# A change to a kernel

A Trainium2 kernel in Tile. Each change is traced through the code before it is run; then its result is given, and at the end why.

## The inputs

From the reference program:

~~~python
kernel_name = 'mk_recurrent_d1_jaxref_r8_9c4b99'
~~~

The reference program's inputs, by name, type and shape:

~~~text
L0_attn_u: float32 [2, 1024, 512]
L0_attn_Lambda_ri: float32 [64, 2]
L0_attn_p_ri: float32 [64, 2]
L0_attn_q_ri: float32 [64, 2]
L0_attn_Vc_ri: float32 [64, 64, 2]
L0_attn_Ct_ri: float32 [1, 64, 2]
L0_attn_Bp: float32 [64, 1]
L0_attn_D: float32 [1]
L0_attn_log_step: float32 [1]
L0_ffn_w1: float32 [1376, 512]
L0_ffn_w3: float32 [1376, 512]
L0_ffn_w2: float32 [512, 1376]
L0_ffn_lora_A1: float32 [16, 512]
L0_ffn_lora_B1: float32 [1376, 16]
L0_ffn_lora_A3: float32 [16, 512]
L0_ffn_lora_B3: float32 [1376, 16]
L0_ffn_lora_A2: float32 [16, 1376]
L0_ffn_lora_B2: float32 [512, 16]
~~~

## The kernel

This version passes the check below. Parts that the changes do not touch are left out, as marked.

~~~python
import heapq
import itertools
import math
from collections import deque
from contextlib import ExitStack
import concourse.bass as bass
import concourse.tile as tile
from concourse import mybir
from concourse.masks import make_identity, make_upper_triangular
from concourse._compat import with_exitstack
F32 = mybir.dt.float32
I32 = mybir.dt.int32
AF = mybir.ActivationFunctionType
ALU = mybir.AluOpType
P = 128
DIM = 512
NDC = DIM // P
NST = 64
HID = 1376
NHC = (HID + P - 1) // P
R = 16
LORA_SCALE = 32.0 / 16.0
EPS = 1e-5
TB = 512
NTT = TB // P
NPAIR = NHC // 2
LAST = 2 * NPAIR
LASTR = HID - LAST * P
HALF = DIM // 2
JW = 2 * P
LSPLIT = 6 * P
A_AT = {1: 0, 2: 1, 3: 6, 4: 2, 5: 3, 6: 4, 7: 5}
B_AT = {1: 0, 2: 1, 3: 2, 4: 6, 5: 3, 6: 4, 7: 5}
PLACES = ((1, 0), (6, 3), (2, 4), (7, 5), (5, 6), (3, 9), (4, 13))
SOON = ((1, 0), (6, 3), (2, 4), (7, 5), (5, 6), (3, 9), (4, 11))
def newton_rsqrt(nc, pool, v, shape):
    y = pool.tile(shape, F32, tag="rs_y", name="rs_y")
    t = pool.tile(shape, F32, tag="rs_t", name="rs_t")
    nc.vector.tensor_scalar(
        y.bitcast(I32), v.bitcast(I32), -0.5, float(0x5F3759DF), ALU.mult, ALU.add
    )
    for _ in range(3):
        nc.vector.tensor_tensor(t, y, y, ALU.mult)
        nc.vector.scalar_tensor_tensor(t, t, -0.5, v, ALU.mult, ALU.mult)
        nc.vector.scalar_tensor_tensor(y, t, 1.5, y, ALU.add, ALU.mult)
    return y
def exp_neg(nc, pool, x, times):
    magic = 1.5 * 2.0**23
    n = pool.tile([P, 1], F32, tag="ex_n", name="ex_n")
    nx = pool.tile([P, 1], F32, tag="ex_x", name="ex_x")
    r = pool.tile([P, 1], F32, tag="ex_r", name="ex_r")
    p = pool.tile([P, 1], F32, tag="ex_p", name="ex_p")
    two_n = pool.tile([P, 1], I32, tag="ex_2n", name="ex_2n")
# ... lines 54 to 74 left out
    out = pool.tile([P, 1], F32, tag="ex_out", name="ex_out")
# ... lines 76 to 101 left out
):
    nc = tc.nc
    NB = x.shape[0] // TB
    NSB = NB // 2
    NJ = TB // JW
# ... lines 107 to 111 left out
    const = ctx.enter_context(tc.tile_pool(name="const", bufs=1))
    dram = ctx.enter_context(
        tc.tile_pool(name="dram", bufs=1, space=bass.MemoryType.DRAM)
    )
    small = ctx.enter_context(tc.tile_pool(name="small", bufs=2))
    psum = ctx.enter_context(
        tc.tile_pool(name="psum", bufs=1, space=bass.MemoryType.PSUM)
    )
    banks = {"x": 2, "y": 2, "w": 2, "aux": 2}
    def bank(tag):
        return psum.tile([P, 512], F32, tag=tag, name=tag, bufs=banks[tag])
    def aux():
        return bank("aux")
    g_dram = dram.tile([NSB * NJ, P, NHC, 2, JW], F32, name="g_dram")
    b12_dram = dram.tile([P, NSB, 2, TB], F32, name="b12_dram")
    i12_dram = dram.tile([P, 3, TB], F32, name="i12_dram")
    UNITS, HOLD = 2 * NSB * NJ, NSB * NJ
    o_dram = dram.tile([HOLD, 2, P, DIM], F32, name="o_dram")
    ident = const.tile([P, P], F32, name="ident")
    tri = const.tile([P, P], F32, name="tri")
    conv = const.tile([P, DIM], F32, name="conv")
    xpool = ctx.enter_context(tc.tile_pool(name="xpool", bufs=1))
    wpool = ctx.enter_context(tc.tile_pool(name="wpool", bufs=2))
    xr = xpool.tile([P, 3, NSB, 2, TB], F32, name="xr")
    tin = ctx.enter_context(ExitStack())
    tinpool = tin.enter_context(tc.tile_pool(name="tinpool", bufs=1, side="right"))
    up = ctx.enter_context(ExitStack())
    upool = up.enter_context(tc.tile_pool(name="upool", bufs=1))
    xt = upool.tile([P, 4, NSB, 2, TB], F32, name="xt")
    t_in = {
        i: tinpool.tile([P, 7, TB], F32, name=f"t_in{i}") for i in (6, 7, 4)
    }
    b12 = [
        upool.tile([P, 2, TB], F32, tag=tag, name=f"b12_{sb}")
        for sb, tag in enumerate(("u3_one", "u3_three"))
    ]
    def value(tag="s"):
        return upool.tile([P, TB], F32, tag=tag, name=tag, bufs={"s": 10, "c": 4}[tag])
    events, now = [], [0.0]
    def at(place, what):
        heapq.heappush(events, (place, next(count), what))
    def after(delay, what):
        at(now[0] + delay, what)
    count = itertools.count()
    def load_x(b):
        room = (None, None, t_in[4], t_in[6])[b]
        tiles = []
        for tt in range(NTT):
            t = value() if room is None else room[:, tt, :]
            nc.sync.dma_start(out=t, in_=x[bass.ds(b * TB + tt * P, P), :])
            tiles.append(t)
        return tiles
    norms, sums_of_x = {}, {}
    def norm_tile(*blocks):
        mv = small.tile([P, len(blocks) * NTT, 2], F32, tag="mv", name="mv")
        for n, b in enumerate(blocks):
            norms[b] = mv[:, n * NTT : (n + 1) * NTT, :]
        return mv
    def norm_stats(b, tiles):
        for tt in tiles:
            stats = small.tile([P, 6], F32, tag="stats", name="stats")
            nc.vector.bn_stats(stats, x_in[b][tt])
            nc.vector.bn_aggr(norms[b][:, tt, :], stats)
    def act_sums(b, tt):
        if tt == 0:
            sums_of_x[b] = small.tile([P, 3, NTT], F32, tag="act_sums", name="act_sums")
        nc.scalar.activation(
            value("c"), x_in[b][tt], AF.Copy, accum_out=sums_of_x[b][:, 0, tt : tt + 1]
        )
    def act_means(b):
        sums = sums_of_x[b]
        nc.gpsimd.tensor_scalar(sums[:, 1, :], sums[:, 0, :], -1.0 / DIM, None, mult)
        nc.gpsimd.tensor_scalar(norms[b][:, :, 0], sums[:, 0, :], 1.0 / DIM, None, mult)
    def act_squares(b, tt):
        one = slice(tt, tt + 1)
        nc.scalar.activation(
            value("c"),
            x_in[b][tt],
            AF.Square,
            bias=sums_of_x[b][:, 1, one],
            accum_out=sums_of_x[b][:, 2, one],
        )
    def act_variances(b):
        nc.gpsimd.tensor_scalar(
            norms[b][:, :, 1], sums_of_x[b][:, 2, :], 1.0 / DIM, None, mult
        )
    def norm_root(mv, *blocks):
        n = len(blocks) * NTT
        veps = small.tile([P, n], F32, tag="veps", name="veps")
        nc.vector.tensor_scalar(veps, mv[:, :, 1], EPS, None, add)
        rstd = newton_rsqrt(nc, small, veps, [P, n])
        shift = small.tile([P, n], F32, tag="shift", name="shift")
        nc.vector.scalar_tensor_tensor(shift, mv[:, :, 0], -1.0, rstd, mult, mult)
        for n, b in enumerate(blocks):
            norms[b] = [t[:, n * NTT : (n + 1) * NTT] for t in (rstd, shift)]
    def normalize(b, on_act=(0, 2)):
        rstd, shift = norms[b]
        for tt, t in enumerate(x_in[b]):
            one = slice(tt, tt + 1)
            if tt in on_act:
                nc.scalar.activation(
                    t, t, AF.Identity, bias=shift[:, one], scale=rstd[:, one]
                )
            else:
                nc.gpsimd.tensor_scalar(t, t, rstd[:, one], shift[:, one], mult, add)
    def transpose(b, tiles, tag="aux"):
        sb, low = divmod(b, 2)
        for tt in tiles:
            ps = bank(tag)
            for dc in range(NDC):
                nc.tensor.transpose(
                    ps[:, dc * P : (dc + 1) * P],
                    x_in[b][tt][:, dc * P : (dc + 1) * P],
                    ident,
                )
            at_ = slice(tt * P, (tt + 1) * P)
            halves = ps.rearrange("p (c k t) -> p c k t", c=2, k=2)
            if low == 0:
                nc.scalar.copy(xr[:, 0:2, sb, :, at_], halves)
            else:
                nc.scalar.copy(b12[sb][:, :, at_], halves[:, 0])
                nc.scalar.copy(xr[:, 2, sb, :, at_], halves[:, 1])
    def outer_token_sum(sb, name):
        b11, b21, b22 = (xr[:, i, sb] for i in range(3))
        t = [xt[:, i, sb] for i in range(4)]
        one, other = {
            1: (b12[sb], b11),
            2: (t[2], b11),
            3: (b22, b12[sb]),
            4: (b21, t[1]),
        }[name]
        nc.vector.tensor_tensor(t[name - 1], one, other, add if name == 2 else sub)
    def spill():
        for sb in range(NSB):
            nc.sync.dma_start(out=b12_dram[:, sb], in_=b12[sb])
        nc.sync.dma_start(out=i12_dram, in_=xr[:, :, 1, 0, :])
    def inner_token_sum(name, raw):
        src, lo, n = (xr, 0, 3) if raw else (xt, 3, 4)
        to = {i: t[:, lo : lo + n, :] for i, t in t_in.items()}
        b11, b21, b12_, b22 = (src[:, :, s, k, :] for s in range(2) for k in range(2))
        if name == 3:
            nc.vector.tensor_tensor(to[7], b22, b12_, sub)
        elif name == 2:
            nc.vector.tensor_tensor(to[6], to[7], b11, add)
        elif name == 4:
            nc.vector.tensor_tensor(to[4], b21, to[6], sub)
        else:
            nc.vector.tensor_tensor(b12_, b12_, b11, sub)
    def token_operand(i, j):
        n = B_AT[i]
        if j in t_in:
            return t_in[j][:, n, :]
        s, k = {1: (0, 0), 2: (0, 1), 5: (1, 0), 3: (1, 1)}[j]
        return (xr[:, n] if n < 3 else xt[:, n - 3])[:, s, k, :]
    lora = {}
    def lora_tiles():
        lora["d"] = const.tile([P, DIM], F32, tag="lo_d", name="lo_d")
        lora["h"] = const.tile([P, LSPLIT], F32, tag="lo_h", name="lo_h")
    def load_lora(srcs, queue, halves):
        for half in halves:
            lo, hi = ((0, LSPLIT), (LSPLIT, HID))[half]
            for i, (d, h) in enumerate(srcs):
                rows = slice(32 * (len(srcs) * half + i), 32 * (len(srcs) * half + i) + R)
                queue.dma_start(out=lora["d"][rows, :], in_=d)
                queue.dma_start(out=lora["h"][rows, : hi - lo], in_=h[:, lo:hi])
    def lora_factors(group, n, lo, width):
        half = int(lo >= LSPLIT)
        rows = slice(32 * (n * half + group), 32 * (n * half + group) + R)
        lo -= half * LSPLIT
        return lora["d"][rows, :], lora["h"][rows, lo : lo + width]
    def lora_product(ps, v, dc, lo, n, start=True):
        d, h = lora_factors(v, 2, lo, n)
        nc.tensor.matmul(
            ps,
            lhsT=d[:, dc * P : (dc + 1) * P],
            rhs=h,
            start=start,
            stop=True,
            skip_group_check=True,
        )
    def merge(to, ps):
        nc.vector.scalar_tensor_tensor(to, ps, LORA_SCALE, to, mult, add)
    def load_pair(c):
        w = wpool.tile([P, 8, 2, 2, P], F32, tag="w", name="w")
        for v, src in enumerate((w1T, w3T)):
            for half in range(2):
                slot = (1, 2, 0, 3)[2 * v + half]
                rows = src[half * HALF : (half + 1) * HALF, 2 * c * P : 2 * (c + 1) * P]
                nc.sync.dma_start(
                    out=w[:, slot].rearrange("p k m h -> p k (m h)"),
                    in_=rows.rearrange("(k p) h -> p k h", p=P),
                )
        return w
    def merge_pair(c, w, half, tag="aux"):
        ps = [bank(tag), bank(tag)]
        for k in range(2):
            for v in range(2):
                n = slice(k * 2 * P, (k + 1) * 2 * P)
                lora_product(ps[v][:, n], v, 2 * half + k, 2 * c * P, 2 * P, k == 0)
        for v in range(2):
            to = w[:, (1, 2, 0, 3)[2 * v + half]].rearrange("p k m h -> p (k m h)")
            after(1.6 + v, lambda to=to, v=v: merge(to, ps[v]))
    def outer_weight_sums(w, names):
        a21, a11, a12, a22, s1, s2, s3, s4_ = (
            w[:, i].rearrange("p k m h -> p (k m h)") for i in range(8)
        )
        sums = {1: (s1, a21, a22, add), 2: (s2, a22, s3, sub), 3: (s3, a11, a21, sub)}
        sums[4] = (s4_, a12, s2, sub)
        for name in names:
            nc.vector.tensor_tensor(*sums[name])
    def inner_weight_sum(w, s, name):
        a11, a12, a21, a22 = (w[:, 1:, k, m, :] for m in range(2) for k in range(2))
        j = {1: 5, 2: 6, 3: 7, 4: 3}[name]
        s[j] = upool.tile([P, 7, P], F32, tag=f"s{j}", name=f"s{j}")
        first, second, op = {
            1: (a21, a22, add),
            2: (s.get(5), a11, sub),
            3: (a11, a21, sub),
            4: (a12, s.get(6), sub),
        }[name]
        nc.vector.tensor_tensor(s[j], first, second, op)
    def weight_operand(w, s, i, j):
        n = A_AT[i]
        if j in (1, 2, 4):
            k, m = {1: (0, 0), 2: (1, 0), 4: (1, 1)}[j]
            return w[:, 1 + n, k, m, :]
        return s[j][:, n, :]
    def load_last():
        both = const.tile([P, 2, 2 * NDC * LASTR], F32, tag="w2b", name="last")
        w, s = (
            both[:, i].rearrange("p (a b h) -> p a b h", a=n, h=LASTR)
            for i, n in enumerate((2, 4))
        )
        for v, src in enumerate((w1T, w3T)):
            nc.sync.dma_start(
                out=w[:, v], in_=src[:, LAST * P :].rearrange("(dc p) h -> p dc h", p=P)
            )
        return w, s
    def lora_last():
        ps = [bank("y"), bank("y")]
        for dc in range(NDC):
            for v in range(2):
                lora_product(
                    ps[v][:, dc * LASTR : (dc + 1) * LASTR], v, dc, LAST * P, LASTR
                )
        return ps
    def merge_last(w, ps, v):
        merge(w[:, v].rearrange("p c h -> p (c h)"), ps[v][:, : NDC * LASTR])
    def last_operands(w, s):
        return [w[:, 0, :2], w[:, 0, 2:], w[:, 1, 2:], *(s[:, i] for i in range(4))]
    def last_sums(w, s):
        a11, a12, a21, a22 = (w[:, v, 2 * k : 2 * k + 2] for v in range(2) for k in range(2))
        nc.gpsimd.tensor_tensor(s[:, 2], a11, a21, sub)
        nc.gpsimd.tensor_tensor(s[:, 1], a22, s[:, 2], sub)
        nc.gpsimd.tensor_tensor(s[:, 0], a21, a22, add)
        nc.gpsimd.tensor_tensor(s[:, 3], a12, s[:, 1], sub)
    w2 = {}
    def load_w2():
        lora_tiles()
        load_lora(((b2T, a2),), nc.sync, (0, 1))
        w2["a"] = wpool.tile([P, 8, DIM], F32, tag="w", name="w2_a")
        w2["b"] = const.tile([P, 3, DIM], F32, tag="w2b", name="w2_b")
        nc.sync.dma_start(
            out=w2["a"], in_=w2T[: 8 * P, :].rearrange("(c p) d -> p c d", p=P)
        )
        nc.sync.dma_start(
            out=w2["b"][:, :2], in_=w2T[8 * P : LAST * P, :].rearrange("(c p) d -> p c d", p=P)
        )
        nc.sync.dma_start(out=w2["b"][:LASTR, 2], in_=w2T[LAST * P :, :])
    def w2_chunk(fc):
        return w2["a"][:, fc] if fc < 8 else w2["b"][: P if fc < LAST else LASTR, fc - 8]
    def merge_down(*chunks):
        made = []
        for fc in chunks:
            rows = P if fc < LAST else LASTR
            ps = aux()[:rows, :]
            d, h = lora_factors(0, 1, fc * P, rows)
            nc.tensor.matmul(ps, lhsT=h, rhs=d, start=True, stop=True)
            made.append((w2_chunk(fc), ps))
        for n, m in enumerate(made):
            after(1.6 + n, lambda m=m: merge(*m))
    s4 = {}
    def s4_tile(shape, name):
        return work.tile(shape, F32, name=name, bufs=1)
    def s4_loads():
        par = s4["par"] = s4_tile([P, 10], "par")
        nc.sync.dma_start(out=par, in_=s4_par)
        vc = s4["vc"] = s4_tile([NST, 2, 2, NST], "vc")
        for half in range(2):
            nc.sync.dma_start(out=vc[:, :, half, :], in_=vcT)
        bp_sb = s4["bp"] = s4_tile([NST, 1], "bp_sb")
        nc.sync.dma_start(out=bp_sb, in_=bp)
# ... lines 404 to 410 left out
    def pause(n):
        for _ in range(n):
            yield
    def s4_room():
        return room["w"][:, 5 * DIM :]
    def s4_resolvent():
# ... lines 417 to 420 left out
        den = const.tile([P, DIM], F32, tag="lo_d", name="den")
# ... lines 422 to 443 left out
        for c in range(2):
            nc.tensor.matmul(
                pb[:, c : c + 1],
                lhsT=s4["vc"][:, c, :, :].rearrange("m h n -> m (h n)"),
                rhs=s4["bp"],
                start=True,
                stop=True,
            )
        yield from pause(3)
# ... lines 453 to 479 left out
    def s4_roots():
        hcol = s4["hcol"]
        edft = s4["edft"] = s4_room().rearrange("p (a c j) -> p a c j", a=3, c=NDC)
        nc.sync.dma_start(out=edft[:, :2], in_=dft)
        ps = aux()
        for lc in range(NDC):
            nc.tensor.matmul(
                ps[:, lc * 8 : (lc + 1) * 8],
                lhsT=s4["res"][:, lc * P : (lc + 1) * P],
                rhs=s4["wv"].rearrange("p v c -> p (v c)"),
                start=True,
                stop=True,
            )
        yield from pause(3)
        k = s4_tile([P, NDC, 8], "k")
        nc.vector.tensor_copy(k.rearrange("p c v -> p (c v)"), ps[:, : NDC * 8])
        yield
        k00r, k00i, k01r, k01i, k10r, k10i, k11r, k11i = (k[:, :, i] for i in range(8))
        cos, sin, cos_l, sin_l = (hcol[:, i, :] for i in range(4))
        def op(name, a, b, o):
            t = s4_tile([P, NDC], name)
            nc.vector.tensor_tensor(t, a, b, o)
            yield
            return t
# ... lines 504 to 509 left out
        ni = yield from op("ni", k10i, cos, mul)
        d2 = yield from op("d2", (yield from op("t0", dr, dr, mul)), (yield from op("t1", di, di, mul)), add)
        nc.vector.reciprocal(d2, d2)
        yield
# ... lines 514 to 526 left out
        for lc in range(NDC):
            e_r, e_i = edft[:, 0, lc, :], edft[:, 1, lc, :]
            a_r, a_i = ar[:, lc : lc + 1], ai[:, lc : lc + 1]
            for i, (f, g, o) in enumerate(((a_i, a_r, add), (a_r, a_i, sub))):
                tz = s4_tile([P, P], "tz")
                nc.vector.tensor_scalar(tz, e_i, f, None, mul)
# ... lines 533 to 537 left out
    def s4_matrix():
# ... lines 539 to 542 left out
        im = lambda lc, sign: ((sign, zr, 1, lc), (sign, zi, 0, lc))
        for n, terms in enumerate((re(0), re(2), (*re(1), *re(3)), (*im(1, 1), *im(3, 0)))):
            for sign, ps in enumerate(banks_):
                mine = [t for t in terms if t[0] == sign]
                for i, (_, z, e, lc) in enumerate(mine):
                    nc.tensor.matmul(
                        ps[:, n * P : (n + 1) * P],
                        lhsT=z[:, lc, :],
                        rhs=edft[:, e, lc, :],
                        start=i == 0,
                        stop=i == len(mine) - 1,
                    )
            yield
        yield from pause(3)
        plus, minus = banks_
        f = s4["res"]
        nc.vector.tensor_copy(f, minus)
        yield
        nc.vector.tensor_tensor(f, plus, f, sub)
        yield
        nc.vector.tensor_tensor(conv[:, :P], f[:, :P], f[:, P : 2 * P], add)
        yield
        nc.vector.tensor_tensor(conv[:, P : 2 * P], f[:, :P], f[:, P : 2 * P], sub)
        yield
        nc.vector.tensor_tensor(conv[:, 2 * P :], conv[:, : 2 * P], f[:, 2 * P :], sub)
        yield
        nc.vector.tensor_tensor(conv[:, : 2 * P], conv[:, : 2 * P], f[:, 2 * P :], add)
        yield
        nc.vector.tensor_tensor(conv[:, :P], conv[:, :P], tri, mult)
        yield
        nc.vector.scalar_tensor_tensor(
            conv[:, :P], ident, s4["par"][:, 9:10], conv[:, :P], mult, add
        )
        yield
    def product(ps, pairs, first):
        for i, (lhsT, rhs) in enumerate(pairs):
            nc.tensor.matmul(
                ps,
                lhsT=lhsT,
                rhs=rhs,
                start=first and i == 0,
                stop=i == len(pairs) - 1,
                skip_group_check=True,
            )
    class Chain:
        def __init__(self, pairs, rows, keep, got, late=0):
            self.pairs, self.rows, self.keep, self.got = pairs, rows, keep, got
            self.late = late
        def snapshot(self, o):
            t = self.keep(o)[: self.rows, :]
            nc.scalar.copy(t, self.x)
            return t
        def total(self, o, t):
            nc.vector.tensor_tensor(t, t, self.y, add)
            self.got(o, t)
        def step(self, i):
            rows = self.rows
            if i == 1:
                self.x = bank("x")[:rows, :]
            elif i == 7:
                self.y = bank("y")[:rows, :]
            to = self.w if i == 2 else self.y if i in (7, 4) else self.x
            product(to, self.pairs(i), i in (1, 7))
            if i == 1:
                self.w = bank("w")[:rows, :]
                nc.scalar.copy(self.w, self.x)
            elif i == 2:
                after(1.2 + self.late, lambda: self.got(11, self.w))
            elif i == 6:
                self.s2 = self.snapshot(21)
            elif i == 5:
                s4_ = self.snapshot(22)
                after(2.1 + self.late, lambda: self.total(22, s4_))
            elif i == 3:
                after(1.2 + self.late, lambda: self.got(12, self.x))
            elif i == 4:
                after(1.2 + self.late, lambda: self.total(21, self.s2))
    def store_g(g, rows, chunk, sb, low):
        nc.sync.dma_start(
            out=g_dram[sb * NJ : (sb + 1) * NJ, :rows, chunk, low, :].rearrange(
                "j p t -> p j t"
            ),
            in_=g.rearrange("p (j t) -> p j t", j=NJ),
        )
    class Gate:
        def __init__(self, rows, chunk, sb):
            self.rows, self.chunk, self.sb, self.c = rows, chunk, sb, {}
        def put(self, o, c, src=None):
            if o < 20:
                after(1.4, lambda: self.silu(o, c, src))
            else:
                self.c[o] = c
                self.pair_up()
        def silu(self, o, c, src):
            nc.scalar.activation(c, c if src is None else src, AF.Silu)
            self.c[o] = c
            self.pair_up()
        def pair_up(self):
            for low, (one, three) in enumerate(((11, 21), (12, 22))):
                if one in self.c and three in self.c:
                    g, act = self.c.pop(three), self.c.pop(one)
                    nc.gpsimd.tensor_tensor(g, act, g, mult)
                    store_g(g, self.rows, self.chunk, self.sb, low)
    def last_chain(ab, sb):
        a, gate = ab, Gate(LASTR, LAST, sb)
        def pairs(i):
            n = B_AT[i]
            b = xr[:, n, sb] if n < 3 else xt[:, n - 3, sb]
            return [(a[A_AT[i]][:, k, :], b[:, k, :]) for k in range(2)]
        def got(o, c):
            if o < 20:
                gate.put(o, value("c")[:LASTR, :], c)
            else:
                gate.put(o, c)
        return Chain(pairs, LASTR, lambda o: value(), got, 1)
    def pair_chains(c, w, s, order):
        st = {}
        def at(name, o):
            key, n = (name + "_one", o - 11) if o < 20 else (name + "_three", o - 21)
            if key not in st:
                st[key] = upool.tile(
                    [P, 2, TB], F32, tag=key, name=key, bufs=2 if key == "ua_three" else 1
                )
            return st[key][:, n, :]
        def plus(o, to, a, b):
            (nc.vector if o < 20 else nc.gpsimd).tensor_tensor(to, a, b, add)
        def chain(j):
            gate = (
                Gate(P, 2 * c + (j in (5, 4)), int(j in (5, 3))) if j in (2, 5, 3, 4) else None
            )
            early3 = j == 3 and order.index(3) < order.index(5)
            if early3:
                st["early3"] = (gate, {})
            def pairs(i):
                return [(weight_operand(w, s, i, j), token_operand(i, j))]
            def keep(o):
                if j == 1 or j == 7 and o > 20:
                    return at("ua" if j == 1 else "u3", o)
                return value()
            def got(o, m):
                ua = at("ua", o)
                if j == 1:
                    if o < 20:
                        nc.scalar.copy(ua, m)
                elif j == 6:
                    plus(o, ua, ua, m)
                elif j == 7:
                    plus(o, at("u3", o), ua, m)
                elif early3:
                    held = st["early3"][1]
                    held[o] = m
                    if o < 20:
                        held[o] = value("c")
                        nc.scalar.copy(held[o], m)
                else:
                    if j == 5:
                        plus(o, ua, ua, m)
                    t = value("c") if o < 20 else m
                    plus(o, t, ua if j in (2, 3) else at("u3", o), m)
                    gate.put(o, t)
                    if j == 5 and "early3" in st:
                        g3, held = st["early3"]
                        plus(o, held[o], held[o], ua)
                        g3.put(o, held[o])
            return Chain(pairs, P, keep, got)
        return [chain(j) for j in order]
    def conv_product(lhs, sb, tok, tag):
        y = bank(tag)
        for sc in range(NDC):
            nc.tensor.matmul(
                y[:, sc * P :],
                lhsT=lhs[sc // 2][:, sb, sc % 2, tok],
                rhs=conv[:, : DIM - sc * P],
                start=(sc == 0),
                stop=(sc == NDC - 1),
            )
        return y
    def add_chain(n, ch, places=PLACES):
        made = []
        def step(i):
            if not made:
                made.append(ch())
            made[0].step(i)
        for i, p in places:
            at(7 * n + p, lambda i=i: step(i))
    x_in = {0: load_x(0)}
    warm = const.tile([P, 1], F32, name="warm")
    nc.gpsimd.memset(warm, 0.0)
    make_identity(nc, ident)
    lora_tiles()
    factors = (a1, b1T), (a3, b3T)
    load_lora(factors, nc.scalar, (1,))
    nc.scalar.activation(warm, warm, AF.Silu)
    load_lora(factors, nc.scalar, (0,))
    x_in[1] = load_x(1)
    make_upper_triangular(nc, tri, 1.0, diag=True)
    w_last, s_last = load_last()
    w_pair, s_pair = {0: load_pair(0)}, {c: {} for c in range(NPAIR)}
    x_in[2], x_in[3] = load_x(2), load_x(3)
    w_pair[1] = load_pair(1)
    for ps in (bank("w"), bank("w")):
        for n in range(12):
            nc.tensor.matmul(
                ps[:, n % 4 * P : (n % 4 + 1) * P],
                lhsT=ident,
                rhs=ident,
                start=n == 0,
                stop=True,
                skip_group_check=True,
            )
    ps_last = lora_last()
    mv = norm_tile(0)
    norm_stats(0, range(NTT))
    norm_root(mv, 0)
    normalize(0)
    transpose(0, range(NTT))
    mv = norm_tile(1)
    norm_stats(1, range(2))
    merge_last(w_last, ps_last, 0)
    norm_stats(1, range(2, NTT))
    norm_root(mv, 1)
    merge_last(w_last, ps_last, 1)
    mv_late = norm_tile(2, 3)
    ab_last = last_operands(w_last, s_last)
    def pair_chain(c, n):
        def make():
            if c not in pairs_made:
                pairs_made[c] = pair_chains(c, w_pair[c], s_pair[c], orders[c])
            return pairs_made[c][n]
        return make
    pairs_made, orders = {}, {}
    for c in range(NPAIR):
        orders[c] = (1, 2, 6, 7, 5, 3, 4)
    orders[0] = (1, 2, 3, 6, 7, 5, 4)
    orders[NPAIR - 1] = (1, 2, 6, 7, 4, 5, 3)
    soon = dict(SOON)
    add_chain(
        0,
        lambda: last_chain(ab_last, 0),
        ((1, -11), (2, -8), (7, -0.4), (6, 1.6), (5, 5.6), (3, 8.6), (4, 11.6)),
    )
    add_chain(
        0,
        pair_chain(0, 0),
        ((1, -2.8), (2, -1.8), (7, 3.6), (6, 4.6), (5, 7.6), (3, 10.6), (4, 13.6)),
    )
    add_chain(0, pair_chain(0, 1), ((1, 12.5), (2, 15), (6, 16), (7, 17), (5, 19), (3, 22.5), (4, 24.5)))
    add_chain(3, lambda: last_chain(ab_last, 1), SOON)
    for n in range(2, 7):
        add_chain(n + 2, pair_chain(0, n), SOON if n < 6 else PLACES)
    for c in range(1, NPAIR):
        for n in range(7):
            hurry = (c, n) in ((NPAIR - 2, 6), (NPAIR - 1, 4))
            add_chain(2 + 7 * c + n, pair_chain(c, n), SOON if hurry else PLACES)
    at(-10, lambda: normalize(1))
    at(-9.9, lambda: last_sums(w_last, s_last))
    at(-9, lambda: merge_pair(0, w_pair[0], 0))
    at(-3.8, lambda: merge_pair(0, w_pair[0], 1))
    for i in range(2):
        at(-6 + i, lambda i=i: transpose(1, range(2 * i, 2 * i + 2), "y"))
    for n, name in enumerate((3, 2, 1)):
        at((-1.9, -1.5, -1)[n], lambda name=name: outer_token_sum(0, name))
        at(-0.6 + 0.3 * n, lambda name=name: outer_weight_sums(w_pair[0], (name,)))
    at(0.4, lambda: outer_token_sum(0, 4))
    at(0.8, lambda: outer_weight_sums(w_pair[0], (4,)))
    for tt in range(NTT):
        at(-6 + 0.8 * tt, lambda tt=tt: norm_stats(2, (tt,)))
        at(-1.4 + 0.1 * tt, lambda tt=tt: act_sums(3, tt))
        at(-0.3 + 0.1 * tt, lambda tt=tt: act_squares(3, tt))
    at(-0.9, lambda: act_means(3))
    at(0.2, lambda: act_variances(3))
    at(9.5, lambda: norm_root(mv_late, 2, 3))
    for b in (2, 3):
        at(9.7 + 0.7 * b, lambda b=b: normalize(b))
        for i in range(2):
            at(9.1 + 2.5 * b + i, lambda b=b, i=i: transpose(b, range(2 * i, 2 * i + 2)))
    for n, name in enumerate((3, 2, 1, 4)):
        at(19.4 + 0.5 * n, lambda name=name: outer_token_sum(1, name))
    at(21.4, spill)
    for name, when in ((1, 15.8), (2, 17), (4, 18.6), (3, 33.3)):
        at(when, lambda name=name: inner_weight_sum(w_pair[0], s_pair[0], name))
    for name, raw, when in (
        (3, True, 22),
        (3, False, 23),
        (2, True, 25.2),
        (2, False, 27.4),
        (1, True, 37.6),
        (1, False, 39.4),
        (4, True, 43),
        (4, False, 45),
    ):
        at(when, lambda name=name, raw=raw: inner_token_sum(name, raw))
    for c in range(NPAIR):
        t0 = 14 + 49 * c
        def ready(j):
            n = orders[c].index(j)
            return 7 * (n + (2 if c == 0 and n > 1 else 0)) + (0 if c == 0 else t0) + 13.3
        if c + 1 < NPAIR:
            nx = c + 1
            def step(what, *args, nx=nx):
                return lambda: what(nx, w_pair[nx], *args)
            if c > 0:
                at(t0 + 7.5, lambda nx=nx: w_pair.update({nx: load_pair(nx)}))
            t1 = t0 + (24 if c == 0 else 16)
            for half in range(2):
                at(18.4 + 2 * half if c == 0 else t1 + 5 * half, step(merge_pair, half))
            for n, name in enumerate((3, 2, 1, 4)):
                at(
                    t1 + 8.5 + 1.5 * n,
                    lambda nx=nx, name=name: outer_weight_sums(w_pair[nx], (name,)),
                )
            for name, when in (
                (3, ready(7)),
                (1, ready(5)),
                (2, ready(5) + 1),
                (4, max(ready(3), ready(5) + 2)),
            ):
                at(
                    when,
                    lambda nx=nx, name=name: inner_weight_sum(w_pair[nx], s_pair[nx], name),
                )
        else:
            at(t0 + 5, load_w2)
            for n in range(6):
                two = (n, n + 6)[: 2 if n < 5 else 1]
                at(t0 + 16.5 + 2 * n, lambda two=two: merge_down(*two))
    g_in, room = {}, {}
    def flat(t):
        return t.rearrange("p a t -> p (a t)")
    def load_g(grp, chunks):
        if grp % 2 == 0:
            g_in[grp] = [
                t[:, : n * DIM].rearrange("p (c m t) -> p c m t", c=n, m=2)
                for t, n in ((flat(t_in[7]), 6), (room.get("w"), NHC - 6))
                if t is not None
            ]
        elif grp not in g_in:
            g = work.tile([P, NHC, 2, JW], F32, tag="g2", name="g2", bufs=1)
            g_in[grp] = [g[:, :6], g[:, 6:]]
        for lo in chunks:
            rows, hi = (P, lo + 2) if lo < LAST else (LASTR, NHC)
            piece = g_in[grp][lo // 6]
            lo_, hi_ = lo % 6, lo % 6 + hi - lo
            nc.sync.dma_start(out=piece[:rows, lo_:hi_], in_=g_dram[grp, :rows, lo:hi])
    def group_piece(grp, i, sums):
        p, n = g_in[grp][i], (3, 2)[i]
        a11, a12, a21, a22 = (
            p[:, k : k + 2 * n - 1 : 2, m] for m in range(2) for k in range(2)
        )
        s2, s3, s4_ = (sums[:, j] for j in range(3))
        parts = [
            lambda t=t, op=op: nc.vector.tensor_tensor(*t, op)
            for t, op in (
                ((s3, a11, a21), sub),
                ((s2, a22, s3), sub),
                ((a21, a21, a22), add),
                ((s4_, a12, s2), sub),
            )
        ]
        return (a11, a12, a22, a21, s2, s3, s4_), parts
    def operands(grp, pieces):
        return [*zip(*pieces), g_in[grp][1][:LASTR, LAST - 6]]
    def second_tokens():
        b12 = flat(t_in[4])[:, 3 * DIM - HALF : 7 * DIM - HALF].rearrange(
            "p (s k t) -> p s k t", s=NSB, k=2
        )
        nc.sync.dma_start(out=b12, in_=b12_dram)
        room["b12"] = b12
    def second_weights():
        pieces = ((w2["a"], 0, 4), (w2["b"], 4, 1))
        b11, b21, b12, b22 = (
            [
                t[:, k : k + 2 * m - 1 : 2, n * HALF : (n + 1) * HALF]
                for t, _, m in pieces
            ]
            for n in range(2)
            for k in range(2)
        )
        t2, t3, t4 = (
            t.rearrange("p (c d) -> p c d", d=HALF)
            for t in (
                flat(t_in[6])[:, : 5 * HALF],
                flat(t_in[6])[:, 5 * HALF : 10 * HALF],
                flat(t_in[4])[:, : 5 * HALF],
            )
        )
        cut = [[t[:, lo : lo + m] for _, lo, m in pieces] for t in (t2, t3, t4)]
        t3_, t2_, t1_, t4_ = (
            [lambda abc=abc, op=op: nc.vector.tensor_tensor(*abc, op) for abc in zip(*of)]
            for *of, op in (
                (cut[1], b22, b12, sub),
                (cut[0], cut[1], b11, add),
                (b12, b12, b11, sub),
                (cut[2], b21, cut[0], sub),
            )
        )
        for n, part in enumerate((t3_[0], t2_[0], t3_[1], t2_[1])):
            after(2.5 * n, part)
        second["t"] = t1_ + t4_
        wl = [w2_chunk(LAST)[:, n * HALF : (n + 1) * HALF] for n in range(2)]
        wld = flat(t_in[6])[:LASTR, 10 * HALF : 11 * HALF]
        after(10, lambda: nc.vector.tensor_tensor(wld, wl[0], wl[1], sub))
        room["b"] = [
            [w2_chunk(k + 2 * c)[:, n * HALF : (n + 1) * HALF] for c in range(NPAIR)]
            for n in range(2)
            for k in range(2)
        ]
        room["t"] = [room["b"][2], *([t[:, c] for c in range(NPAIR)] for t in (t2, t3, t4))]
        room["wl"] = [*wl, wld]
    def second_g():
        room["w"] = wpool.tile([P, 8 * DIM], F32, tag="w", name="room")
        room["zi"] = flat(t_in[7])[:, 6 * DIM :]
        load_g(0, [LAST, 6])
    second = {}
    t0 = 14 + 49 * (NPAIR - 1)
    at(t0 + 29.5, second_weights)
    at(t0 + 34.5, lambda: load_g(0, [0, 2, 4]))
    at(t0 + 39.5, second_g)
    at(t0 + 42.5, lambda: load_g(0, [8]))
    while events:
        now[0], _, what = heapq.heappop(events)
        what()
    nc.sync.dma_start(out=xr[:, :, 1, 0, :], in_=i12_dram)
    up.close()
    work = ctx.enter_context(tc.tile_pool(name="work2", bufs=2, reuse_waits="tile"))
    b11, b21, _, b22 = room["b"]
    tw, (wl0, wl1, wld) = room["t"], room["wl"]
    s4_work = itertools.chain.from_iterable(
        f() for f in (s4_resolvent, s4_roots, s4_matrix)
    )
    def silu(to, src):
        nc.scalar.activation(to, src, AF.Silu)
    class Place:
        def __init__(self, u):
            self.u, (grp, j) = u, divmod(u, 2)
            self.sb, jj = divmod(grp, NJ)
            tt = jj * (JW // P) + j
            self.tok, self.cut = slice(tt * P, (tt + 1) * P), slice(j * P, (j + 1) * P)
            self.rows = [bass.ds((2 * self.sb + h) * TB + tt * P, P) for h in range(2)]
        def load_in(self):
            self.xin = [
                work.tile([P, DIM], F32, tag="xin", name="xin", bufs=4) for _ in range(2)
            ]
            for h in range(2):
                nc.sync.dma_start(out=self.xin[h], in_=x[self.rows[h], :])
        def gates(self):
            self.o = [
                work.tile([P, DIM], F32, tag="o", name="o", bufs=8) for _ in range(2)
            ]
        def conv(self, h, tag):
            return conv_product(lhs[h], self.sb, self.tok, tag)
        def set_aside(self, h):
            nc.sync.dma_start(out=o_dram[self.u, h], in_=self.o[h])
        def take_back(self):
            self.gates()
            for h in range(2):
                nc.sync.dma_start(out=self.o[h], in_=o_dram[self.u, h])
        def result(self, h, y, cols=slice(0, DIM), last=False):
            o = self.o[h][:, cols]
            nc.vector.tensor_tensor(o, o, y[:, cols], mult)
            (nc.vector if last else nc.gpsimd).tensor_tensor(o, o, self.xin[h][:, cols], add)
            nc.sync.dma_start(out=out[self.rows[h], cols], in_=o)
    def unit(u, read, held=None):
        a11, a12, a22, s1, s2, s3, s4_, gl = read
        pl = Place(u)
        cut, last = pl.cut, u == UNITS - 1
        xb, wb, yb = (bank(tag)[:, :HALF] for tag in ("x", "w", "y"))
        pl.gates()
        o0, o1 = pl.o
        if u >= HOLD:
            pl.load_in()
        lo, hi = slice(0, HALF), slice(HALF, DIM)
        def mul(ps, a, b, start=False, more=()):
            chunks = [t[:, c, cut] for t in a for c in range(t.shape[1])]
            product(ps, list(zip(chunks, b)) + list(more), start)
        def snapshot(name):
            t = work.tile([P, HALF], F32, tag=name, name=name, bufs=2)
            nc.scalar.copy(t, xb)
            return t
        mul(xb, a11, b11, True)
        z1 = snapshot("z1")
        yield
        mul(wb, a12, b21, True, [(gl[:, 0, cut], wl0)])
        nc.vector.tensor_tensor(o0[:, lo], z1, wb, add)
        if held:
            held.result(0, held.conv(0, "aux"))
        yield
        mul(xb, s2, tw[1])
        z2 = snapshot("z2")
        silu(o0[:, lo], o0[:, lo])
        if held:
            held.result(1, held.conv(1, "aux"))
        yield
        mul(yb, s3, tw[2], True, [(gl[:, 1, cut], wl1)])
        yield
        mul(xb, s1, tw[0])
        z4 = snapshot("z4")
        nc.vector.tensor_tensor(o1[:, hi], z4, yb, add)
        p3 = xb, s4_, b22, False, [(gl[:, 0, cut], wl1)]
        p4 = yb, a22, tw[3], False, [(gl[:, 1, cut], wld)]
        if last:
            silu(o1[:, hi], o1[:, hi])
            y = [pl.conv(0, "aux"), pl.conv(1, "aux")]
            pl.result(1, y[1], hi)
            pl.result(0, y[0], lo)
            yield
            mul(*p4)
            nc.vector.tensor_tensor(o1[:, lo], z2, yb, add)
            silu(o1[:, lo], o1[:, lo])
# ... lines 1052 to 1054 left out
            silu(o0[:, hi], xb)
            pl.result(0, y[0], hi, True)
            return
        y0 = pl.conv(0, "aux") if u >= HOLD else None
# ... lines 1059 to 1074 left out
    def sums_room():
        return work.tile([P, 3, NPAIR, JW], F32, tag="s2", name="s2", bufs=2)
    def following(grp):
        sums = sums_room()
        two = [
            group_piece(grp, i, sums[:, :, c]) for i, c in enumerate((slice(3), slice(3, NPAIR)))
        ]
        return operands(grp, [t[0] for t in two]), two[0][1] + two[1][1]
    def run(units, parts=(), s4_steps=0, s4_from=0):
        units, parts = deque(units), deque(parts)
        for n in itertools.count():
            while units and next(units[0], units) is units:
                units.popleft()
            if not units:
# ... lines 1089 to 1098 left out
    read = operands(0, [t[0] for t in two])
# ... lines 1100 to 1107 left out
    for u in range(2, UNITS):
        grp, j = divmod(u, 2)
        ahead = grp + 1 < UNITS // 2
        if u == 2:
            second_tokens()
            lhs = [[xr[:, 0], xr[:, 1]], [room["b12"], xr[:, 2]]]
        if u + 1 >= HOLD and u + 1 < UNITS:
            held[u + 1] = Place(u + 1 - HOLD)
            held[u + 1].take_back()
# ... lines 1117 to 1122 left out
        more = ()
        if ahead and j == 1:
            after_, more = following(grp + 1)
        run([unit(u, read, held.get(u))], more, 8 if u < HOLD else 0)
# ... lines 1127 to 1129 left out
_OUT = ((2, 1024, 512), "float32")
def _tables():
    import numpy as np
    lp, lc, j = np.arange(P)[:, None], np.arange(NDC)[None, :], np.arange(P)
    l = 4 * lp + lc
    cos, sin = np.cos(np.pi * l / DIM), np.sin(np.pi * l / DIM)
    turn = 2.0 * np.pi * (l[:, :, None] * j % DIM) / DIM
    return {
        "half_row": np.concatenate([cos.T.ravel(), sin.T.ravel()])[None, :].astype(np.float32),
        "half_col": np.stack([cos, sin, cos / DIM, sin / DIM], axis=1).astype(np.float32),
        "dft": np.stack([np.cos(turn), np.sin(turn)], axis=1).astype(np.float32),
    }
def kernel(**inputs):
# ... lines 1143 to 1145 left out
    def attn(name):
        return np.asarray(inputs["L0_attn_" + name])
    def ffn(name):
        return np.asarray(inputs["L0_ffn_" + name])
# ... lines 1150 to 1175 left out
    }
    nc = bacc.Bacc("TRN2", target_bir_lowering=False, num_devices=1)
    arrays, args = {}, []
    for name, a in given.items():
        a = np.ascontiguousarray(a)
        arrays[f"in_{name}_dram"] = a
        args.append(
            nc.dram_tensor(
# ... lines 1184 to 1187 left out
    res = nc.dram_tensor(
# ... lines 1189 to 1195 left out
~~~

## The check

Each version is built for the chip and then run in the instruction-level simulator with its race detector on. The run must end, and the outputs must be finite and agree with the reference within bounds. A version can fail by a data race, a semaphore race, a deadlock, NaN or inf, wrong values, a read of memory that it has not written, or a refusal by the build. The simulator fills memory that was never written with NaN and refuses most reads of bytes that still belong to an earlier tile. Tile gives a tile its slot at its first write; tiles of one tag take their slots in the order in which the code first writes them, while other ready work may be reordered; a deadlock over slots is found when the kernel is built.

## Change 1, to the kernel above

~~~diff
--- before.py
+++ after.py
@@ -740,22 +740,28 @@
     w_pair, s_pair = {0: load_pair(0)}, {c: {} for c in range(NPAIR)}
     x_in[2], x_in[3] = load_x(2), load_x(3)
     w_pair[1] = load_pair(1)
-    for ps in (bank("w"), bank("w")):
-        for n in range(12):
+    def keep_warm(ps, n, first=False):
+        for i in range(n):
             nc.tensor.matmul(
-                ps[:, n % 4 * P : (n % 4 + 1) * P],
+                ps[:, i % 4 * P : (i % 4 + 1) * P],
                 lhsT=ident,
                 rhs=ident,
-                start=n == 0,
+                start=first and i == 0,
                 stop=True,
                 skip_group_check=True,
             )
+    primed = bank("w"), bank("w")
+    for ps in primed:
+        keep_warm(ps, 12, True)
     ps_last = lora_last()
     mv = norm_tile(0)
     norm_stats(0, range(NTT))
     norm_root(mv, 0)
     normalize(0)
-    transpose(0, range(NTT))
+    for i in range(2):
+        keep_warm(primed[1], (5, 2)[i])
+        transpose(0, range(2 * i, 2 * i + 2))
+    keep_warm(primed[1], 4)
     mv = norm_tile(1)
     norm_stats(1, range(2))
     merge_last(w_last, ps_last, 0)
@@ -779,14 +785,14 @@
     add_chain(
         0,
         lambda: last_chain(ab_last, 0),
-        ((1, -11), (2, -8), (7, -0.4), (6, 1.6), (5, 5.6), (3, 8.6), (4, 11.6)),
+        ((1, -11), (2, -8), (7, -2), (6, 1.6), (5, 5.6), (3, 8.6), (4, 11.6)),
     )
     add_chain(
         0,
         pair_chain(0, 0),
-        ((1, -2.8), (2, -1.8), (7, 3.6), (6, 4.6), (5, 7.6), (3, 10.6), (4, 13.6)),
+        ((1, -4), (2, -1.8), (7, 3.6), (6, 4.6), (5, 7.6), (3, 10.6), (4, 13.6)),
     )
-    add_chain(0, pair_chain(0, 1), ((1, 12.5), (2, 15), (6, 16), (7, 17), (5, 19), (3, 22.5), (4, 24.5)))
+    add_chain(0, pair_chain(0, 1), ((1, 12.5), (2, 14.1), (6, 15), (7, 16), (5, 19), (3, 22.5), (4, 24.5)))
     add_chain(3, lambda: last_chain(ab_last, 1), SOON)
     for n in range(2, 7):
         add_chain(n + 2, pair_chain(0, n), SOON if n < 6 else PLACES)
@@ -801,7 +807,7 @@
     for i in range(2):
         at(-6 + i, lambda i=i: transpose(1, range(2 * i, 2 * i + 2), "y"))
     for n, name in enumerate((3, 2, 1)):
-        at((-1.9, -1.5, -1)[n], lambda name=name: outer_token_sum(0, name))
+        at((-2.3, -1.5, -1)[n], lambda name=name: outer_token_sum(0, name))
         at(-0.6 + 0.3 * n, lambda name=name: outer_weight_sums(w_pair[0], (name,)))
     at(0.4, lambda: outer_token_sum(0, 4))
     at(0.8, lambda: outer_weight_sums(w_pair[0], (4,)))
@@ -811,25 +817,26 @@
         at(-0.3 + 0.1 * tt, lambda tt=tt: act_squares(3, tt))
     at(-0.9, lambda: act_means(3))
     at(0.2, lambda: act_variances(3))
-    at(9.5, lambda: norm_root(mv_late, 2, 3))
-    for b in (2, 3):
-        at(9.7 + 0.7 * b, lambda b=b: normalize(b))
-        for i in range(2):
-            at(9.1 + 2.5 * b + i, lambda b=b, i=i: transpose(b, range(2 * i, 2 * i + 2)))
-    for n, name in enumerate((3, 2, 1, 4)):
-        at(19.4 + 0.5 * n, lambda name=name: outer_token_sum(1, name))
-    at(21.4, spill)
-    for name, when in ((1, 15.8), (2, 17), (4, 18.6), (3, 33.3)):
+    at(6.9, lambda: norm_root(mv_late, 2, 3))
+    at(7.3, lambda: normalize(2))
+    at(7.4, lambda: normalize(3, (0,)))
+    for n, place in enumerate((12.1, 12.8, 13.7, 14.4)):
+        b, i = divmod(n, 2)
+        at(place, lambda b=b, i=i: transpose(2 + b, range(2 * i, 2 * i + 2)))
+    for name, when in ((3, 15.7), (2, 15.9), (1, 17.3), (4, 18.4)):
+        at(when, lambda name=name: outer_token_sum(1, name))
+    at(19.4, spill)
+    for name, when in ((1, 12.7), (2, 13.4), (4, 14), (3, 33.3)):
         at(when, lambda name=name: inner_weight_sum(w_pair[0], s_pair[0], name))
     for name, raw, when in (
-        (3, True, 22),
-        (3, False, 23),
-        (2, True, 25.2),
-        (2, False, 27.4),
-        (1, True, 37.6),
-        (1, False, 39.4),
-        (4, True, 43),
-        (4, False, 45),
+        (3, True, 20.3),
+        (3, False, 21.5),
+        (2, True, 23.4),
+        (2, False, 25.4),
+        (1, True, 35.6),
+        (1, False, 38.2),
+        (4, True, 40.6),
+        (4, False, 43),
     ):
         at(when, lambda name=name, raw=raw: inner_token_sum(name, raw))
     for c in range(NPAIR):
@@ -845,10 +852,10 @@
                 at(t0 + 7.5, lambda nx=nx: w_pair.update({nx: load_pair(nx)}))
             t1 = t0 + (24 if c == 0 else 16)
             for half in range(2):
-                at(18.4 + 2 * half if c == 0 else t1 + 5 * half, step(merge_pair, half))
+                at(5.7 + 3.2 * half if c == 0 else t1 + 5 * half, step(merge_pair, half))
             for n, name in enumerate((3, 2, 1, 4)):
                 at(
-                    t1 + 8.5 + 1.5 * n,
+                    14.5 + 0.2 * n if c == 0 else t1 + 8.5 + 1.5 * n,
                     lambda nx=nx, name=name: outer_weight_sums(w_pair[nx], (name,)),
                 )
             for name, when in (
~~~

### Trace

1. Hunks in order.
- Warm-up: `keep_warm` adds 5, 2 and 4 identity matmuls without `start` into `primed[1]` (tag "w"), around a split `transpose(0, ...)` (tag "aux").
- Chain places: `last_chain` 0 step 7 at -2; pair (0,0) step 1 at -4; pair (0,1) steps 2, 6, 7 at 14.1, 15, 16 (tags "x", "y", "w").
- `outer_token_sum(0, 3)` at -2.3.
- Blocks 2, 3: `norm_root` 6.9, `normalize` 7.3, 7.4 (block 3: tile 0 on ScalarE, the rest on GpSimd), transposes 12.1 to 14.4; token sums, `spill`, inner sums earlier.
- Pair 1: `merge_pair` at 5.7, 8.9 ("aux"); `outer_weight_sums` at 14.5 to 15.1.

2. Tile derives its semaphores from the traced order, so the questions are traced order and slots. Does `keep_warm` hold a "w" slot that is needed? All its calls are traced before the event loop; the first chain write to "w" is `nc.scalar.copy(self.w, self.x)` at -11. The matmuls wait only on `ident`, so both slots free. Step 2 accumulates without `start` onto the ScalarE copy and needs the written-bits set: the 12 priming matmuls cover all four 128-column groups after the single `start`, and the added ones, with `first` False, clear nothing. Their sums stay small and are never read.

3. Step 7 of `last_chain` 0 at -2 reads `B_AT[7]=5`, so `xt[:, 2, 0]`, which is `t[2]`, written by `outer_token_sum(0, 3)` at -2.3 from `xr[:, 2, 0]` and `b12[0]`. Those come from `transpose(1, ...)` at -6 and -5. `A_AT[7]=5` is `s[:, 2]`, written by `last_sums` at -9.9. Both precede the read. The four "y" transpose banks are copied out at once, so the slot is available.

4. Pair (0,0) step 1 at -4: j=1, `A_AT[1]=0`, operand `w[:, 1, 0, 0, :]`, slot 1. `merge_pair(0, w, 0)` at -9 merges slot `(1,2,0,3)[0]=1` at -7.4 and slot 0 at -6.4. Slot 1 is merged before -4; half 1 at -3.8 touches only slots 2 and 3. Its "x" and "w" banks are the second slots; `last_chain` frees its "w" by the Silu at -8+2.2+1.4 = -4.4.

5. Pair (0,1), j=2. Step 1 at 12.5 takes "x": `last_chain` 0 reads its x last at 8.6+2.2+1.4 = 12.2, pair (0,0) at 11.8. Step 7 at 16 takes "y": totals at 13.8 and 14.8 have released both. `got(11)` at 15.3 reads `ua_one[:, 0]`, written at -0.6. Operands are `w[:, 1+n, 1, 0]` and the sb 0 tokens, all written by 0.8. This chain is sound.

6. Tag "aux", two slots, in traced order: merge half 0 at 5.7 takes two banks, read by merges at 7.3 and 8.3; half 1 at 8.9, merges at 10.5 and 11.5; transposes from 12.1, each copied immediately. Every pair is read before the next is written. `load_pair(1)` is traced before the loop into the second "w" slot of `wpool`, and `lora` lives until `load_w2`. The weight sums at 14.5 (name 3), 14.7 (2, reads `s3`), 14.9, 15.1 (4, reads `s2`) follow 11.5 and respect their own order.

7. Norms: `mv_late` is filled by `norm_stats(2)` up to -3.6 and `act_variances(3)` at 0.2, before 6.9. `normalize` at 7.3 and 7.4 works in place on `t_in[4]` and `t_in[6]` slices, after `act_squares` ends at 0.0. The GpSimd `tensor_scalar` has SBUF operands only and stays within each partition. Transposes: n=0,1 give block 2 at 12.1, 12.8; n=2,3 give block 3 at 13.7, 14.4. `b12[1]` is complete at 14.4.

8. `outer_token_sum(1, ·)`: 3 at 15.7, 2 at 15.9 (reads `t[2]`), 1 at 17.3, 4 at 18.4 (reads `t[1]`). The first reader of sb 1 is `last_chain` 1 at 21+0. `spill` at 19.4 reads `b12` and `xr[:, :, 1, 0]`, which is overwritten at 35.6. The tags `u3_one`/`u3_three` are reused by chain j=7, from 42.

9. `inner_weight_sum` for pair 0 reads `w[:, 1:, k, m]`, complete at 0.8. Name 1 (s5) at 12.7, name 2 (s6, reads s5) at 13.4, name 4 (s3, reads s6) at 14. The order holds.

10. `inner_token_sum` writes: name 3 into `t_in[7]` at 20.3, 21.5 (raw reads `xr` sb 1; the other reads `xt` sb 1, complete at 18.4). Name 2 into `t_in[6]` at 23.4, 25.4, after block 3's x left it at 14.4. Name 4 into `t_in[4]` at 40.6, 43, from `to[6]`. Readers: order (1,2,3,6,7,5,4) puts j=3 at 28, j=6 at 35, j=7 at 42, j=5 at 49, j=4 at 56. All writes come earlier.

11. Name 1 overwrites `src[:, :, 1, 0, :]` in place: `xr` at 35.6, `xt` at 38.2. Does an earlier-meant reader now come later? `last_chain` 1 reads `b[:, k, :]` for both k of sb 1, SOON from 21: step 1 at 21, 6 at 24, 2 at 25, 7 at 26, 5 at 27, 3 at 30 (`xr[:, 2]`), 4 at 21+11 = 32 (`xt[:, 3]`). All are below 35.6. Chain j=3 runs 28 to 39 but reads (s,k)=(1,1), which name 1 leaves alone. Names 3 read the unmodified `b12_` at 20.3, 21.5. Chain j=5 wants the modified values, from 49.

12. Tag "s", ten slots; the reordered `keep` calls matter. Blocks 0 and 1 take eight, freed by -5. Snapshots: `last_chain` 0 at 1.6 and 5.6, j=2 at 15 and 19; j=1 uses `ua_three`. At most four are live. Tag "c", four slots: Gate tiles at -5.8 and 10.8, paired at 13.8 and 8.7+ (12 with 22 at 12.2); j=2 takes one at 15.3, held to 25.7. The act dummies between -1.4 and 0 cycle through the remaining three, unchanged. `last_chain` 1 and j=3 places are unchanged.

13. Bank "w" for j=2 is written at 12.5, accumulated at 14.1, read at 15.3. The Trainium skill ("PSUM — Partial Sum Buffer") states that only a `first_mm` matmul or a narrow transpose clears a bank's bits. "w" banks never receive one after priming, provided the tag keeps its two banks; moved `start=True` work lands in "aux" and "y". No pool grows. Tag "veps"/"shift"/"rs_y" with two bufs: the third root at 6.9 reuses block 0's slots, long released.

14. The left-out parts (`run`, `unit`, the s4 functions) follow the event loop and are not examined; what they receive (`xr` restored from `i12_dram`, `b12_dram`) is spilled before modification.

15. No fault was found. The riskiest moved accesses are the read of `xt[:, 2, 0]` at -2, closed by `at((-2.3, -1.5, -1)[n], ...)`, and the in-place name 1 at 35.6, closed by `(4, 11)` in `SOON` placing the last read at 32. A slot deadlock from scheduler reordering remains possible but none follows from the traced order. The version is expected to pass.

Verdict before the run: it passes the check (chance of passing: 88 in 100).

### Result

The version passed the check. It also gave the right result on a Trainium2 chip.

## Why change 1 passed

A near version read memory that it had not written, or went out of bounds:

~~~text
RuntimeError: Attempt to read data for psum tensor w_221 (id: 5) accessed memory that's potentially conflicting with
  - w_152 (line 122, id: 1)
~~~

From that version to this one:

~~~diff
--- before.py
+++ after.py
@@ -741,6 +741,5 @@
     x_in[2], x_in[3] = load_x(2), load_x(3)
     w_pair[1] = load_pair(1)
-    def keep_warm(n, first=False):
-        ps = bank("w")
+    def keep_warm(ps, n, first=False):
         for i in range(n):
             nc.tensor.matmul(
@@ -752,6 +751,7 @@
                 skip_group_check=True,
             )
-    for _ in range(2):
-        keep_warm(12, True)
+    primed = bank("w"), bank("w")
+    for ps in primed:
+        keep_warm(ps, 12, True)
     ps_last = lora_last()
     mv = norm_tile(0)
@@ -760,7 +760,7 @@
     normalize(0)
     for i in range(2):
-        keep_warm((5, 2)[i])
+        keep_warm(primed[1], (5, 2)[i])
         transpose(0, range(2 * i, 2 * i + 2))
-    keep_warm(4)
+    keep_warm(primed[1], 4)
     mv = norm_tile(1)
     norm_stats(1, range(2))
~~~

The weak place is the 5 + 2 + 4 added matmuls, all without `start`. The Trainium skill ("PSUM — Partial Sum Buffer") states that such a matmul adds to the old value where the written-bit is set, and priming sets it on all 512 columns. The deciding rule is the simulator's, seen in the message: that add is a read, and the bytes must belong to the tile named.

`primed = bank("w"), bank("w")` and `keep_warm(primed[1], ...)` keep this right. The 12 priming matmuls wrote all four 128-column groups of that same tile, so each later add reads its own bytes.

The near version had `ps = bank("w")` inside `keep_warm`. `keep_warm((5, 2)[i])` then took a third "w" tile in a two-slot tag and added onto bytes it had not written. Likely `w_221` is that tile and `w_152` a primed one; the message names tensors, not the instruction.

`Chain.step` also accumulates without `start` into a fresh "w" tile, but `nc.scalar.copy(self.w, self.x)` writes it first.

By the skill page the chip would add onto stale data without an error, and nothing uses these sums, so harm there is unlikely (not run).

The trace in hindsight. The forecast was right. Step 2 decided it (priming covers all four groups), but it tested slots and bits, not tile ownership, and step 15 ranked other accesses as riskiest.

Step 8: "The first reader of sb 1 is `last_chain` 1 at 21+0" is false: `spill` (19.4) and `inner_token_sum(3, True)` (20.3) read `xr` sb 1 earlier.

Step 13: "never receive one after priming" is false: `unit` has `mul(wb, a12, b21, True, ...)`, after the event loop. "lands in "aux" and "y"" omits "x": pair (0,0) step 1, moved to -4, starts there.

None changes the outcome. Step 13 assumed "w" keeps its banks; step 14 calls `run`, `unit` and the s4 functions left out, which is false for much of them: most of `unit` and large parts of the s4 functions are printed, and step 14 did not read them. The build settles step 15's slot-deadlock doubt.

To carry over. When a change adds matmuls without `start`, dummy ones included, check that the output is the same tile that an earlier instruction wrote, not a new `tile()` of the same PSUM tag.
